# A change to a kernel

A Trainium2 kernel in raw Bass. Each change is traced through the code before it is run; then its result is given, and at the end why.

## The inputs

The reference program's inputs, by name, type and shape:

~~~text
x: float32 [4, 512, 512]
fside_BxSxS_0: float32 [4, 512, 512]
cond_512: float32 [4, 128]
L0_cond_w: float32 [512]
L0_cond_u: float32 [512]
L0_ffn_rms_weight: float32 [512]
L0_ffn_router_w: float32 [512, 8]
L0_ffn_w_gate: float32 [8, 512, 256]
L0_ffn_w_up: float32 [8, 512, 256]
L0_ffn_w_down: float32 [8, 256, 512]
L0_ffn_sw_gate: float32 [512, 256]
L0_ffn_sw_up: float32 [512, 256]
L0_ffn_sw_down: float32 [256, 512]
L1_cond_w: float32 [512]
L1_cond_u: float32 [512]
L1_ffn_gate_w: float32 [32, 512]
L1_ffn_w1: float32 [32, 512, 352]
L1_ffn_w2: float32 [32, 352, 512]
L1_ffn_w3: float32 [32, 512, 352]
L1_ffn_sw1: float32 [512, 704]
L1_ffn_sw2: float32 [704, 512]
L1_ffn_sw3: float32 [512, 704]
~~~

## The kernel

This version passes the check below. Parts that the changes do not touch are left out, as marked.

~~~python
from contextlib import ExitStack
import concourse.bass as bass
from concourse import mybir
P = 128
T = 2048
D = 512
NT = T // P
ROWS = T + 512
CAP = 512
F32 = mybir.dt.float32
F16 = mybir.dt.float16
I32 = mybir.dt.int32
# ... lines 13 to 26 left out
R0, S1, R1, NBLK = 16, 55, 87, 215
BATCHES = ((0, 0), (0, 1), (0, 2), (0, 3), (1, 2), (1, 3), (1, 0), (1, 1))
KX = 16
def kind(n):
    if n < R0:
        return "shared", 0, n
    if n < S1:
        return "routed", 0, n - R0
    if n < R1:
        return "shared", 1, n - S1
    return "routed", 1, n - R1
def finished(n):
    what, l, j = kind(n)
    if what == "shared" and l == 1:
        return S1 + j // 2, j % 2 == 0, j % 2 == 1
    return (n if n < S1 else n - 16), True, True
def xslot(n):
    what, l, j = kind(n)
# ... lines 45 to 50 stand in the diff
        for c in range(3):
            out.append((0, e, c * 1024, 1024, e * 3072 + c * 1024, "pool" if 3 <= len(out) < 14 else "dve"))
    for m, e in enumerate([32, 33] + list(range(32))):
        for c in range(4):
            pool = c % 2 == 1 if m < 2 else m < SLOTS1
            out.append((1, e, c * 1088, 1088, (m % SLOTS1) * 4352 + c * 1088, "pool" if pool else "dve"))
    return out
PIECES = pieces()
def place1(e):
    return ((e + 2 if e < 32 else e - 32) % SLOTS1) * 4352
def low_count(k):
    who = PIECES[k][5]
    return who, sum(p[5] == who for p in PIECES[:k + 1])
def gate_step(i):
    return min(i + 5, 17)
def stages():
    done = dict(load=0, hi=0, lo=0)
# ... lines 68 to 72 left out
    def splits(n, low=True):
        for _ in range(n):
            if done["hi"] < done["load"]:
                yield "w_hi", done["hi"]
                done["hi"] += 1
                if low:
                    yield from low_half()
# ... lines 80 to 83 left out
    def weights(n, upto):
        for _ in range(n):
            yield from loads(2, upto)
            yield from splits(1)
            yield from loads(2, upto)
# ... lines 89 to 91 left out
    yield from loads(2, 27)
# ... lines 93 to 97 left out
    def second_half(u, piece=()):
# ... lines 99 to 105 left out
        yield from piece
# ... lines 107 to 116 left out
    def next_half():
# ... lines 118 to 121 left out
        if second:
            yield from second_half(u)
# ... lines 124 to 133 left out
    for s in range(19):
        now = [i for i in range(NT) if gate_step(i) == s]
        turned = [i for i in range(NT) if gate_step(i) + 1 == s]
        b = s - 7
        if s >= 14:
            yield from loads(2, 27)
        for g in range(3):
            if s == 4 * g + 10:
                yield "r_top", g
                yield "r_red", g
        for i in turned:
            yield "f_hi", i
# ... lines 146 to 158 left out
        for i in turned:
            yield "f_lo", i
            yield "row", i
            yield "x_turn", i
        for i in range(3, NT):
            if min(i + 2, 15) == s:
                yield "x_load", i
        for i in range(NT):
            if min(i + 4, 16) == s:
                yield "f_tanh", i
        if s < 16:
            yield from second_half(s, low_half() if s >= 5 else ())
        if b >= 0:
            yield "gu_pe", b
        for i in turned:
            yield "f_turn", i
            yield "logit", i
        if b >= 0:
            yield "gu", b
        if b >= 1:
            yield "x2_load", b - 1
            yield "h_turn", b - 1
# ... lines 181 to 188 left out
        if s < 14:
            yield from loads(2, 27)
        if s < 3 or s >= 15:
            yield from splits(2 if s >= 15 else 1)
        elif s >= 4:
            yield from splits(1, low=False)
        if b >= 2:
            yield "down", b - 2
        if s == 2:
            yield "dummies", 0
    yield "r_top", 3
    yield "r_red", 3
    yield "gu_pe", 12
    yield "r_pos", 3
    yield "r_wts", 3
    yield from loads(2, 27)
    yield "table0", 0
    for j in range(3):
        yield "gather", R0 + j
    for j in range(-4, NB0 + 2):
        n = R0 + j
        if n >= R0 and n + 3 < S1:
            yield "gather", n + 3
        if R0 <= n + 2 < S1:
            yield "x_turn", n + 2
        if 12 < n < S1:
            yield "gu_pe", n
        yield from turn_made()
        if n < R0:
            yield from weights(2, 27)
        if j >= -2 and ((j + 2) * 32 // 42 != (j + 1) * 32 // 42 or j >= 39):
            yield from next_half()
        if n < S1:
            yield "gu", n
        if n > R0 - 2:
            yield from after_half()
        if n - 1 < R0:
            yield "x2_load", n - 1
        if n - 1 < S1:
            yield "h_turn", n - 1
        if n - 2 < S1:
            yield "down", n - 2
        if j >= 37:
            yield "y_load", j - 37
    while half[0] < 64:
        yield from next_half()
        yield from after_half()
# ... lines 236 to 271 stand in the diff
                if 0 <= slot - 1 - 2 * (4 * g + 6) < 6:
                    yield "hot_pe", 6 * g + slot - 1 - 2 * (4 * g + 6)
# ... lines 274 to 281 stand in the diff
            for g in range(4):
                if h == 1 and s == 4 * g + 4:
                    yield "r_top", 4 + g
                if h == 0 and s == 4 * g + 5:
                    yield "r_red", 4 + g
                if h == 1 and s == 4 * g + 5:
                    yield "r_wts", 4 + g
# ... lines 289 to 313 stand in the diff
        if 0 <= j - 1 < NB1:
            yield "h_turn", n - 1
        if 0 <= j - 2 < NB1:
            yield "down", n - 2
        if j >= 3:
            ready = 63 + 4 * ((j - 5) // 4) if j >= 5 else 59
            yield from weights(2 if j < 12 else 1, min(ready, len(PIECES)))
    yield "end", 0
def outputs():
    had, out = {}, []
    for n in range(NBLK):
        o, _, last = finished(n)
        if last:
            how = "add" if n >= R1 else "store"
            had[how, o % 4] = had.get((how, o % 4), 0) + 1
            out.append((how, had[how, o % 4]))
    return out
OUT = outputs()
def build(nc, xtok, fT, cst, svec, cond, rout, gatew, W0, W1, Y1):
    with ExitStack() as ctx:
        ctx.enter_context(nc.allow_low_precision(reason="sums of at most 16 ones are exact in float16"))
        def sb(name, shape, dt=F32):
            return ctx.enter_context(nc.sbuf_tensor(name, shape, dt))
        def sem(name):
            return ctx.enter_context(nc.semaphore(name))
        X = [nc.dram_tensor(f"xrows{l}", [ROWS, D + 32 * l], F32, kind="Internal").ap() for l in range(2)]
        SL = nc.dram_tensor("slots0", [NB0 * P, D], F32, kind="Internal").ap()
        Y0 = nc.dram_tensor("y0rows", [T, D], F32, kind="Internal").ap()
        BASE = nc.dram_tensor("base1", [1024, D], F32, kind="Internal").ap()
        Y = [Y0, Y1]
        WD = [W0, W1]
        psG = [[ctx.enter_context(nc.psum_tensor(f"psG{a}{c}", [P, 512], F32)) for c in range(2)] for a in range(2)]
        psX = ctx.enter_context(nc.psum_tensor("psX", [P, 512], F32))
        psH = ctx.enter_context(nc.psum_tensor("psH", [P, 512], F32))
        psO = [ctx.enter_context(nc.psum_tensor(f"psO{a}", [P, 512], F32)) for a in range(2)]
        C = sb("C", [P, 528])
        ident, iota, U32f, dconst, tid = C[:, 0:128], C[:, 128:256], C[:, 256:384], C[:, 384:512], C[:, 512:528]
# ... lines 351 to 356 stand in the diff
        rmsw = sb("rmsw", [P, 4])
        rw = [sb("rw0", [P, 4, 8]), sb("rw1", [P, 4, 32])]
        dec = sb("dec", [P, 2, 4, 4])
        dcm = sb("dcm", [P, 2, 4, 4])
        dcg = sb("dcg", [P, 2, 4, 4])
        cs = sb("cs", [P, 8, 8])
        Whi = sb("Whi", [P, 9 * 3072], F16)
        Wlo = sb("Wlo", [P, 9 * 3072], F16)
        ST = [sb(f"ST{i}", [P, 1088]) for i in range(2)]
        K = [sb(f"wkK{i}", [P, 512]) for i in range(2)]
        EK = sb("wkEK", [P, 512])
        EU = [sb(f"wkEU{i}", [P, 512]) for i in range(2)]
        EKV = sb("wkEKV", [P, 512])
        FD = [sb(f"wkFD{i}", [P, 512]) for i in range(2)]
        FN = [sb(f"wkFN{i}", [P, 512]) for i in range(2)]
        RT = [sb(f"RT{i}", [P, 4, 512]) for i in range(2)]
        HT32 = sb("HT32", [P, 512])
        cnd = HT32[:, :].rearrange("p (b k) -> p b k", b=4)
        sm = sb("sm", [P, NT, 4])
        XSp = [sb(f"XSp{i}", [P, 2, 512], F16) for i in range(4)]
        XG = [sb(f"XG{i}", [P, D + 32]) for i in range(3)]
        zero, squares = XG[0], XG[2]
        XR = [sb(f"XR{i}", [P, 512])[:, :] for i in range(4)] + [XG[i][:, 0:512] for i in range(2)]
# ... lines 380 to 383 left out
        HS = [sb(f"HS{i}", [P, 2, 384], F16) for i in range(2)]
# ... lines 385 to 395 left out
        mask = sb("mask", [P, 4, 32], F16)
        mred = sb("mred", [P, 32], F16)
        macc = [sb(f"macc{i}", [P, 32], F16) for i in range(5)]
# ... lines 399 to 409 left out
        le = sb("le", [P, 39, 8], F16)
        wk0 = sb("wk0", [P, NT, 2])
        sl0 = sb("sl0", [P, 2 * NT], U32)
        def pair(ap):
            return ap.rearrange("p (a r n) -> p a r n", a=2, r=4)
        AB = [[pair(RT[1][:, i, :].bitcast(F16)) for i in range(2)],
# ... lines 416 to 418 left out
        d_const, d_zero = sem("d_const"), sem("d_zero")
        d_k = [sem(f"d_k{i}") for i in range(2)]
        d_x = [sem(f"d_x{i}") for i in range(6)]
        d_y = [sem(f"d_y{i}") for i in range(6)]
        d_pick = [sem(f"d_pick{i}") for i in range(2)]
        d_x2 = [sem(f"d_x2{i}") for i in range(4)]
        d_w = [sem(f"d_w{i}") for i in range(2)]
        d_g = [sem(f"d_g{i}") for i in range(3)]
        d_t = [sem(f"d_t{i}") for i in range(4)]
        d_row = [sem(f"d_row{i}") for i in range(6)]
        d_gatew = [sem(f"d_gatew{i}") for i in range(2)]
        d_base = [sem(f"d_base{i}") for i in range(2)]
        d_back = [sem(f"d_back{i}") for i in range(8)]
        d_store = [sem(f"d_store{i}") for i in range(4)]
        d_add = [sem(f"d_add{i}") for i in range(4)]
        s_zero, s_c16, s_cs0, s_cs1, s_dec, s_one, s_gain, s_exw, s_half, s_rms, s_rw = (sem(n) for n in (
            "s_zero", "s_c16", "s_cs0", "s_cs1", "s_dec", "s_one", "s_gain", "s_exw", "s_half", "s_rms", "s_rw"))
        (k_ekr, k_eu, k_min, k_ekv, k_fd, k_fn, k_gd, k_gn, k_sd, k_sn, k_den, k_euv, k_max, k_num, k_rec, k_out,
         k_turned, k_rt) = (sem(n) for n in (
             "k_ekr", "k_eu", "k_min", "k_ekv", "k_fd", "k_fn", "k_gd", "k_gn", "k_sd", "k_sn", "k_den", "k_euv",
             "k_max", "k_num", "k_rec", "k_out", "k_turned", "k_rt"))
        f_part, f_x1, f_tanh, f_gate, f_sq, f_var, f_pow, f_turned, f_ht, f_hi, f_lo, f_lgm, f_lg = (sem(n) for n in (
            "f_part", "f_x1", "f_tanh", "f_gate", "f_sq", "f_var", "f_pow", "f_turned", "f_ht", "f_hi", "f_lo", "f_lgm", "f_lg"))
        r_sub, r_ex, r_et, r_mask, r_wd, r_red, r_pos, r_posr, r_hot, r_tab, r_idx, r_cnt, r_cni, r_exp, r_wk, r_sl = (
            sem(n) for n in ("r_sub", "r_ex", "r_et", "r_mask", "r_wd", "r_red", "r_pos", "r_posr", "r_hot", "r_tab",
# ... lines 444 to 451 stand in the diff
            return ap.to_broadcast(shape)
        def unit(n):
            l, b = BATCHES[n // 4]
            return l, b, n % 4
        def tile(f):
            return divmod(f, NT)
        def low(k):
            who, count = low_count(k)
            return (w_lov if who == "dve" else w_lop), count
        def last_pieces(n):
            what, l, j = kind(n)
            if l == 0:
                ks = range(3) if what == "shared" else range(3, 27)
            else:
                m = j % 2 if what == "shared" else 2 + j // 4
                ks = range(27 + 4 * m, 31 + 4 * m)
            return sorted({PIECES[k][5]: k for k in ks}.values())
        def spare(k):
            if k < 27:
                return None
            m = (k - 27) // 4
            if m < SLOTS1:
                return S1 - 1
            return R1 - 1 if m - SLOTS1 < 2 else R1 + 4 * (m - SLOTS1 - 2) + 3
        def bank(o):
            return 0 if S1 <= o < 71 else o % 2
        def shared_of(o):
            return o + 1 if o < R0 else o - S1 + 17
        def routed_of(o):
            return o - R0 + 1 if o < S1 else o - 71 + NB0 + 1
        def landed(eng, o):
# ... lines 483 to 497 stand in the diff
            elif z < 71:
                eng.wait_ge(b_gu, S1 + 2 * (z - S1) + 2)
            else:
                eng.wait_ge(b_gu, R1 + z - 71 + 1)
        def rows_stored(f):
            return f // 6 + 1
        def k_bank(n):
            return psX if n < KX else psG[0][1]
        f_bank = [psG[0][1], psX]
        l_bank = [psG[1][1], psX]
        def k_ready(f):
            l, i = tile(f)
            return 4 * i // 16 * 4 + 4 if l == 0 else (24 + i // 4 * 4 + 4 if i < 8 else 32)
        block = ctx.enter_context(nc.Block())
        @block.sync
        def _(eng):
# ... lines 514 to 534 left out
            def k_back(i):
                eng.wait_ge(f_gate, NT + i - 8 + 1)
                eng.wait_ge(k_rt, 32)
                S.dma_start(RT[i // 4 % 2][:, i % 4, :], BASE[(i - 8) * P:(i - 7) * P, :]).then_inc(d_back[i - 8], 16)
            def x_load(f):
                if f >= 6:
                    eng.wait_ge(f_turned, f - 5)
                    eng.wait_ge(f_lo, f - 5)
# ... lines 543 to 545 left out
            def y_load(i):
# ... lines 547 to 550 left out
                if i >= 6:
                    eng.wait_ge(b_outv, shared_of(S1 + i - 6))
                S.dma_start(X1[i % 6][:, :], Y0[i * P:i * P + P, :]).then_inc(d_y[i % 6], 16)
            def x2_load(o):
                if o >= 4:
                    landed(eng, o - 4)
                S.dma_start(OB[o % 4][:, :], xtok[o * P:o * P + P, :]).then_inc(d_x2[o % 4], 16)
            def row(f):
                l, i = tile(f)
                eng.wait_ge(f_lo, f + 1)
                S.dma_start(X[l][i * P:i * P + P, 0:D],
                            place_of(i if l == 0 else S1 + i).bitcast(F32)).then_inc(d_row[f % 6], 16)
            def x_turn(z):
                if z < NT or S1 <= z < 71:
                    eng.wait_ge(f_lo, z + 1 if z < NT else NT + z - S1 + 1)
                else:
                    g = gathered(z)
# ... lines 568 to 576 stand in the diff
            def r_wts(g):
                b = g - 4
                if b < 0:
                    return
                eng.wait_ge(r_wd, b + 1)
                S.dma_start(X[1][b * 512:b * 512 + 512, D:D + 32].rearrange("(q p) e -> p q e", p=P),
                            Wd[b % 2][:, :, :]).then_inc(d_gatew[b % 2], 16)
            def w_load(k):
                l, e, c0, cw, at, who = PIECES[k]
                if k >= 2:
                    eng.wait_ge(*low(k - 2))
                S.dma_start(ST[k % 2][:, 0:cw], WD[l][e][:, c0:c0 + cw]).then_inc(d_w[k % 2], 16)
            def down(n):
                what, l, j = kind(n)
                o, first, last = finished(n)
                if what == "shared" and last:
                    i = j if l == 0 else j // 2
                    eng.wait_ge(b_outv, shared_of(o))
                    S.dma_start(Y[l][i * P:i * P + P, :], OB[o % 4][:, :]).then_inc(d_store[o % 4], 16)
                if what == "routed" and l == 0:
                    eng.wait_ge(b_outa, routed_of(o))
# ... lines 598 to 602 left out
            mine = dict(setup=setup, dummies=dummies, k_load=k_load, k_store=k_store, k_back=k_back, x_load=x_load,
                        y_load=y_load, x2_load=x2_load, row=row, x_turn=x_turn, r_wts=r_wts, w_load=w_load, down=down,
                        end=end)
            for what, n in stages():
                if what in mine:
                    mine[what](n)
        @block.gpsimd
        def _(eng):
# ... lines 611 to 626 left out
            def w_lo(k):
                l, e, c0, cw, at, who = PIECES[k]
                if who == "pool":
                    eng.wait_ge(w_hi, k + 1)
                    G.tensor_tensor(Wlo[:, at:at + cw], ST[k % 2][:, 0:cw], Whi[:, at:at + cw],
                                    ALU.subtract).then_inc(w_lop, 1)
            def gather(n):
                what, l, j = kind(n)
                g = n - R0 if l == 0 else NB0 + j
                if j == 0:
                    eng.wait_ge(r_idx, l + 1)
                    eng.wait_ge(d_zero, 16 * 12)
                    for f in range(NT * l + 10, NT * l + 16):
                        eng.wait_ge(d_row[f % 6], 16 * rows_stored(f))
                    if l == 1:
                        for o in range(2):
                            eng.wait_ge(d_gatew[o], 16 * 2)
                if g < 3:
                    eng.wait_ge(f_turned, NT)
                    eng.wait_ge(f_lo, NT)
                    eng.wait_ge(f_sq, NT)
# ... lines 648 to 655 stand in the diff
                G.indirect_dma_start(
                    out=XG[g % 3][:, 0:w], out_offset=None, in_=X[l][:, :],
                    in_offset=bass.IndirectOffsetOnAxis(ap=idx[l][:, j:j + 1], axis=0)).then_inc(d_g[g % 3], 16)
            def down(n):
                what, l, j = kind(n)
                if what == "shared" or l == 0:
                    return
                o, first, last = finished(n)
                eng.wait_ge(b_outa, routed_of(o))
                if j % 4 == 0:
                    for p in range(o - 4, o):
                        landed(eng, p)
                G.indirect_dma_start(
                    out=Y1[:, :], out_offset=bass.IndirectOffsetOnAxis(ap=idx[1][:, j:j + 1], axis=0),
                    in_=OB[o % 4][:, :], in_offset=None, compute_op=ALU.add).then_inc(d_add[o % 4], 16)
            def pick(i):
                if i == 0:
                    eng.wait_ge(r_sl, 1)
                    eng.wait_ge(k_rt, 32)
                    for o in range(S1 - 4, S1):
# ... lines 676 to 683 left out
            mine = dict(k_mul=k_mul, k_num=k_num_, f_var=f_var_, w_lo=w_lo, gather=gather, pick=pick, down=down)
            for what, n in stages():
                if what in mine:
                    mine[what](n)
        @block.scalar
        def _(eng):
            def setup(_):
                eng.wait_ge(s_cs0, 1)
                A.activation(cs[:, 1, 0:4], cs[:, 0, 0:4], ACT.Exp, scale=-1.0).then_inc(s_cs1, 1)
                eng.wait_ge(d_const, 5 * 16)
                A.activation(cs[:, 6, :], sv[:, 0:8], ACT.Exp).then_inc(s_exw, 1)
                eng.wait_ge(s_exw, 1)
                A.activation(cs[:, 7, :], cs[:, 6, :], ACT.Exp, scale=-1.0).then_inc(s_exw, 1)
            def k_exp(n):
# ... lines 698 to 703 left out
                A.activation(EK[:, :], K[n % 2][:, :], ACT.Exp).then_inc(k_ekr, 1)
                if n >= 2:
                    eng.wait_ge(k_num, n - 1)
                A.activation(EU[n % 2][:, :], K[n % 2][:, :], ACT.Exp, bias=u).then_inc(k_eu, 1)
            def k_fwd(n):
# ... lines 709 to 713 left out
                A.activation(FD[n % 2][:, 0:511], FD[n % 2][:, 0:511], ACT.Copy, scale=gain).then_inc(k_gd, 1)
                eng.wait_ge(k_fn, n + 1)
                A.activation(FN[n % 2][:, 0:511], FN[n % 2][:, 0:511], ACT.Copy, scale=gain).then_inc(k_gn, 1)
            def k_turn(n):
# ... lines 718 to 722 left out
                if n == 20:
                    eng.wait_ge(r_tab, 8)
                    for z in range(12, NT):
                        x_there(eng, z)
                        eng.wait_ge(d_row[z % 6], 16 * rows_stored(z))
                if bb >= 6:
                    eng.wait_ge(d_base[b % 2], 16)
                A.copy(RT[b % 2][:, :, c * P:c * P + P],
                       k_bank(n)[:, :].rearrange("p (q c) -> p q c", q=4)).then_inc(k_rt, 1)
            def f_tanh_(f):
                if f < NT:
                    eng.wait_ge(d_x[f % 6], 16 * (f // 6 + 1))
                    src = XR[f % 6]
                else:
                    eng.wait_ge(f_x1, f - NT + 1)
                    eng.wait_ge(f_turned, f - 5)
                    eng.wait_ge(f_lo, f - 5)
                    src = X1[(f - NT) % 6][:, :]
                    if f % 6 in (4, 5):
                        for z in (S1 - 3, S1 - 2):
                            x_there(eng, z)
                A.activation(XR[f % 6], src, ACT.Tanh, scale=0.5).then_inc(f_tanh, 1)
            def f_sq_(f):
                eng.wait_ge(f_gate, f + 1)
                if f >= 1:
                    eng.wait_ge(f_sq, f)
                A.activation(squares[:, 0:512], XR[f % 6], ACT.Square, accum_out=sm[:, f, 0:1]).then_inc(f_sq, 1)
            def f_hi_(f):
                l, i = tile(f)
                z = f if l == 0 else S1 + i
                if l == 0:
# ... lines 754 to 761 stand in the diff
                eng.wait_ge(f_turned, f + 1)
                if f >= 1:
                    eng.wait_ge(f_lgm, f)
                A.copy(HT32[:, :], f_bank[tile(f)[0]][:, :]).then_inc(f_ht, 1)
            def r_top(g):
                l, b = divmod(g, 4)
                E, K_ = EXPERTS[l], TOPK[l]
                eng.wait_ge(r_sub, g + 1)
                A.activation(ex[:, :, 0:E], ex[:, :, 0:E], ACT.Exp).then_inc(r_ex, 1)
                if l == 0:
                    A.activation(et[:, :, 0:K_], et[:, :, 0:K_], ACT.Exp).then_inc(r_et, 1)
            def w_hi_(k):
                l, e, c0, cw, at, who = PIECES[k]
                st, hi = ST[k % 2][:, 0:cw], Whi[:, at:at + cw]
                eng.wait_ge(d_w[k % 2], 16 * (k // 2 + 1))
                if spare(k) is not None:
                    eng.wait_ge(b_down, spare(k) + 1)
                if l == 0 and k == 0:
                    eng.wait_ge(s_rms, 1)
                if l == 0 and c0 < 2048:
                    for h in range(2):
                        q = c0 // 512 + h
                        dst = (st if who == "pool" else hi)[:, h * 512:h * 512 + 512]
                        op = A.activation(dst, st[:, h * 512:h * 512 + 512], ACT.Copy, scale=rmsw[:, q:q + 1])
                else:
                    op = A.activation(st if who == "pool" else hi, st, ACT.Copy, scale=WS)
                if who == "pool":
                    op.then_inc(w_scl, 1)
                    eng.wait_ge(w_scl, low_count(k)[1])
# ... lines 791 to 796 stand in the diff
                eng.wait_ge(b_gu, n + 1)
                if n >= 2:
                    eng.wait_ge(b_ht, n - 1)
                A.activation(H32[a][:, 0:F], psG[a][0][:, 0:F], ACT.Tanh, scale=0.5 * UN).then_inc(b_tanh, 1)
            def h_turn(n):
                a, w = n % 2, NKS[kind(n)[1]] * P
                eng.wait_ge(b_ht, n + 1)
                if n >= 2:
                    eng.wait_ge(b_down, n - 1)
                A.copy(HS[a][:, 0, 0:w], psH[:, 0:w]).then_inc(b_hshi, 1)
            def down(n):
                what, l, j = kind(n)
                if what == "shared":
                    return
                o, first, last = finished(n)
                eng.wait_ge(b_down, n + 1)
                landed(eng, o - 4)
                scale = UN
                if l == 1:
                    eng.wait_ge(b_wsl, j + 1)
# ... lines 817 to 823 stand in the diff
                    mine[what](n)
        @block.vector
        def _(eng):
            links = [0]
            def after(op):
                links[0] += 1
                op.then_inc(v_link, 1)
                eng.wait_ge(v_link, links[0])
            def setup(_):
                V.memset(zero[:, :], 0.0).then_inc(s_zero, 1)
                V.memset(ones16[:, :], 1.0)
                V.memset(ones[:, :], 1.0)
                V.memset(half[:, :], -0.5).then_inc(s_half, 1)
                for h in H32:
                    V.memset(h[:, :], 0.0)
# ... lines 839 to 844 stand in the diff
                                       in1=bc(sv[:, 16:20].unsqueeze(2), [P, 4, 8]), op0=ALU.mult,
                                       op1=ALU.mult).then_inc(s_rw, 1)
                eng.wait_ge(s_cs1, 1)
                after(V.tensor_scalar(cs[:, 2, 0:4], cs[:, 1, 0:4], 1.0, None, ALU.add))
                after(V.reciprocal(cs[:, 3, 0:4], cs[:, 2, 0:4]))
                after(V.tensor_scalar(cs[:, 4, 0:4], cs[:, 3, 0:4], 0.5, 0.5, ALU.mult, ALU.add))
                after(V.tensor_scalar(cs[:, 5, 0:4], cs[:, 3, 0:4], 0.1, 0.4, ALU.mult, ALU.add))
                eng.wait_ge(s_exw, 2)
                for l in range(2):
                    for c in range(4):
                        V.tensor_scalar(dec[:, l, c, :], cs[:, 4, 0:4], cs[:, 7, 4 * l + c:4 * l + c + 1], None,
                                        ALU.mult).then_inc(s_dec, 1)
                eng.wait_ge(s_dec, 8)
                V.tensor_scalar(dcm[:, :, :, :], dec[:, :, :, :], -1.0, 1.0, ALU.mult, ALU.add).then_inc(s_one, 1)
                eng.wait_ge(s_one, 1)
                V.scalar_tensor_tensor(out=dcg[:, :, :, :], in0=dec[:, :, :, :], scalar=1.0, in1=dcm[:, :, :, :],
                                       op0=ALU.add, op1=ALU.mult).then_inc(s_gain, 1)
# ... lines 862 to 931 left out
            def f_lo_(f):
                l, i = tile(f)
                z = f if l == 0 else S1 + i
                at = place_of(z)
                eng.wait_ge(f_hi, f + 1)
                V.scalar_tensor_tensor(out=at[:, 512:1024], in0=XR[f % 6], scalar=sm[:, f, 2:3] if l == 0 else XS,
                                       in1=at[:, 0:512], op0=ALU.mult, op1=ALU.subtract).then_inc(f_lo, 1)
# ... lines 939 to 950 left out
            def r_top(g):
# ... lines 952 to 1023 left out
            def hots(l, h):
# ... lines 1025 to 1028 left out
                elif l == 1:
                    eng.wait_ge(b_down, S1)
                else:
                    x_there(eng, 12 + h)
                    eng.wait_ge(d_row[h], 16 * rows_stored(12 + h))
# ... lines 1034 to 1041 left out
            def hot(h):
# ... lines 1043 to 1077 left out
            def table1(_):
                eng.wait_ge(r_tab, 8 + 24)
                rows(1, psO[1][:, 0:NB1], idt)
            def w_lo(k):
# ... lines 1082 to 1084 left out
                eng.wait_ge(w_hi, k + 1)
# ... lines 1086 to 1095 left out
            def weight(n):
                j = n - R1
                g, e = NB0 + j, j // 4
                eng.wait_ge(d_g[g % 3], 16 * (g // 3 + 1))
                if j >= 8:
                    eng.wait_ge(b_outa, g - 7)
                V.tensor_copy(WSL[:, n % 8:n % 8 + 1], XG[g % 3][:, D + e:D + e + 1]).then_inc(b_wsl, 1)
            def gu(n):
                l, a = kind(n)[1], n % 2
                F = INNER[l]
                g, u = (psG[a][0][:, 0:F], psG[a][0][:, F:2 * F]) if l == 0 else (psG[a][0][:, 0:F], psG[a][1][:, 0:F])
                H = H32[a][:, 0:F]
                eng.wait_ge(b_tanh, n + 1)
                V.scalar_tensor_tensor(out=H, in0=H, scalar=1.0, in1=g, op0=ALU.add, op1=ALU.mult).then_inc(b_sil, 1)
                eng.wait_ge(b_sil, n + 1)
                V.scalar_tensor_tensor(out=H, in0=H, scalar=0.5 * XS * UN * UN, in1=u, op0=ALU.mult,
                                       op1=ALU.mult).then_inc(b_h, 1)
            def h_turn(n):
                a, w = n % 2, NKS[kind(n)[1]] * P
                eng.wait_ge(b_hshi, n + 1)
                V.tensor_tensor(HS[a][:, 1, 0:w], psH[:, 0:w], HS[a][:, 0, 0:w], ALU.subtract).then_inc(b_hslo, 1)
            def down(n):
                what, l, j = kind(n)
                o, first, last = finished(n)
                if what == "routed" or not last:
                    return
                eng.wait_ge(b_down, n + 1)
# ... lines 1123 to 1128 left out
                V.scalar_tensor_tensor(out=OB[o % 4][:, :], in0=psO[bank(o)][:, :], scalar=UN, in1=before[:, :],
                                       op0=ALU.mult, op1=ALU.add).then_inc(b_outv, 1)
            mine = dict(setup=setup, k_min=k_min_, k_fwd=k_fwd, k_bwd=k_bwd, k_den=k_den_, k_max=k_max_, k_rec=k_rec_,
                        k_out=k_out_, x_sum=x_sum, gate=gate, f_var=f_var_, f_lo=f_lo_, logit=logit, r_top=r_top, r_red=r_red_,
                        r_wts=r_wts, r_slot=r_slot, hot=hot, table0=table0, table1=table1, w_lo=w_lo, weight=weight, gu=gu,
                        h_turn=h_turn, down=down)
            for what, n in stages():
                if what in mine:
                    mine[what](n)
        @block.tensor
        def _(eng):
            columns = {}
            seen = dict(logit=0, pos=0)
            def k_turn(n):
# ... lines 1143 to 1148 left out
                if n == KX:
                    eng.wait_ge(f_ht, NT)
                for q in range(4):
                    op = M.transpose(bank_[:, q * P:q * P + P], FN[n % 2][:, q * P:q * P + P], ident)
                op.then_inc(k_turned, 1)
            def logits_free():
                if seen["logit"]:
                    eng.wait_ge(f_lg, seen["logit"])
                if seen["pos"]:
                    eng.wait_ge(r_posr, seen["pos"])
            def f_turn(f):
# ... lines 1160 to 1162 left out
                if l == 1:
                    logits_free()
                if f >= 1:
                    eng.wait_ge(f_ht, f)
                for q in range(4):
                    op = M.transpose(bx[:, q * P:q * P + P], XR[f % 6][:, q * P:q * P + P], ident)
                op.then_inc(f_turned, 1)
            def logit(f):
# ... lines 1171 to 1175 left out
                logits_free()
                for q in range(4):
                    op = M.matmul(l_bank[l][:, 0:E], HT32[:, q * P:q * P + P], rw[l][:, q, :],
# ... lines 1179 to 1181 left out
            def r_pos_(g):
# ... lines 1183 to 1187 left out
                logits_free()
                if g == 0:
                    eng.wait_ge(s_c16, 1)
                for q in range(4):
                    outp = psl[:, q * E:q * E + E]
                    op = M.matmul(outp, U16[:, :], mask[:, q, 0:E], start=True, stop=(q == 0 and b == 0))
                    for r in range(q):
                        op = M.matmul(outp, ones16[:, :], mask[:, r, 0:E], start=False, stop=(r == q - 1 and b == 0))
                    if b:
                        op = M.matmul(outp, ones16[:, :], macc[b][:, 0:E], start=False, stop=True)
                op.then_inc(r_pos, 1)
                seen["pos"] += 1
            def hots(l, h, out):
                A16, B16 = AB[l][h % 2][:, 0], AB[l][h % 2][:, 1]
                n, last = out.shape[1], (7, 23)[l]
                eng.wait_ge(r_hot, 8 * l + h + 1)
                for r in range(4):
                    op = M.matmul(out, A16[:, r, :], B16[:, r, 0:n], start=(h == 0 and r == 0),
                                  stop=(h == last and r == 3))
                op.then_inc(r_tab, 1)
            def hot_pe(h):
                if h == 0:
                    eng.wait_ge(b_outa, NB0)
                hots(1, h, psO[1][:, 0:NB1])
            def table0(_):
                logits_free()
                M.matmul(l_bank[0][:, 0:8], ones16[:, :], macc[4][:, 0:8], start=True, stop=True).then_inc(r_cnt, 1)
# ... lines 1215 to 1220 stand in the diff
                hx = XSp[xslot(n) % 4]
                x_there(eng, xslot(n))
                if n >= 2:
                    eng.wait_ge(b_h, n - 1)
                for k in last_pieces(n):
                    eng.wait_ge(*low(k))
                if n == R0:
                    eng.wait_ge(r_exp, 1)
                if n == S1:
                    eng.wait_ge(k_rt, 32)
                    eng.wait_ge(r_idx, 1)
                if what == "routed" and l == 0:
                    r = M.value_load(ebi[0:1, j:j + 1], min_val=0, max_val=7)
                    def w(half_, off, width):
                        return half_[:, bass.ds(r * 3072 + off, width)]
                else:
                    at = 8 * 3072 if l == 0 else place1(32 + j % 2 if what == "shared" else j // 4)
# ... lines 1238 to 1244 left out
                for q in range(4):
                    off = q * 2 * F
                    for x, half_ in ((0, Whi), (0, Wlo), (1, Whi)):
                        first, last = q == 0 and x == 0 and half_ is Whi, q == 3 and x == 1
                        for o, c, nn in outs:
                            op = M.matmul(o, hx[:, x, q * P:q * P + P], w(half_, off + c, nn), start=first, stop=last)
                op.then_inc(b_gu, 1)
            def h_turn(n):
                a = n % 2
                eng.wait_ge(b_h, n + 1)
                if n >= 1:
                    eng.wait_ge(b_hslo, n)
                for q in range(NKS[kind(n)[1]]):
                    op = M.transpose(psH[:, q * P:q * P + P], H32[a][:, q * P:q * P + P], ident)
                op.then_inc(b_ht, 1)
            def down(n):
                what, l, j = kind(n)
                NK, a = NKS[l], n % 2
                o, first, last = finished(n)
                eng.wait_ge(b_hslo, n + 1)
                if first:
                    before = o - 1 if S1 < o < 71 or o == S1 else o - 2
                    if o == 71:
                        eng.wait_ge(r_idx, 2)
                    elif before >= 0 and (before < R0 or S1 <= before < 71):
                        eng.wait_ge(b_outv, shared_of(before))
                    elif before >= 0:
                        eng.wait_ge(b_outa, routed_of(before))
                off0 = 8 * INNER[l]
                for q in range(NK):
                    for x, half_ in ((0, Whi), (0, Wlo), (1, Whi)):
                        op = M.matmul(psO[bank(o)][:, :], HS[a][:, x, q * P:q * P + P],
                                      columns[n](half_, off0 + q * 512, 512),
                                      start=(q == 0 and x == 0 and half_ is Whi and first),
# ... lines 1279 to 1285 stand in the diff
def kernel(**inputs):
    import numpy as np
    import concourse.bacc as bacc
    from concourse.bass_utils import run_bass_kernel_spmd
    f = {k: np.asarray(v) for k, v in inputs.items()}
    x = np.ascontiguousarray(f["x"].reshape(2048, 512))
    fT = np.ascontiguousarray(f["fside_BxSxS_0"].reshape(2048, 512).T)
    cst = np.zeros((128, 528), np.float32)
    p = np.arange(128)
    cst[:, 0:128] = np.eye(128)
    cst[:, 128:256] = p[None, :]
    cst[:, 256:384] = p[:, None] < p[None, :]
    cst[:, 384:512] = 2049 + 128 * (p[None, :] % 4) + p[:, None]
    cst[:, 512:528] = 128 * np.arange(16)[None, :] + p[:, None] + 1
    def cols(v):
        return v.reshape(4, 128).T
    svec = np.ascontiguousarray(np.concatenate(
# ... lines 1303 to 1306 left out
    def pack(gate, up, downw, nk):
        e, _, F = gate.shape
        gu = np.concatenate([gate, up], axis=2).reshape(e, 4, 128, 2 * F).transpose(0, 2, 1, 3).reshape(e, 128, 8 * F)
# ... lines 1310 to 1312 left out
        return np.ascontiguousarray(np.concatenate([gu, dp], axis=2))
# ... lines 1314 to 1331 left out
~~~

## The check

Each version is built for the chip and then run in the instruction-level simulator with its race detector on. The run must end, and the outputs must be finite and agree with the reference within bounds. A version can fail by a data race, a semaphore race, a deadlock, NaN or inf, wrong values, a read of memory that it has not written, or a refusal by the build. The simulator fills memory that was never written with NaN and refuses most reads of bytes that still belong to an earlier tile.

## Change 1, to the kernel above

~~~diff
--- before.py
+++ after.py
@@ -45,6 +45,10 @@
     if l == 0:
         return n
     return S1 + j // 2 if what == "shared" else 71 + j
+def by_pe(z):
+    return z >= 71 and (z < 71 + 12 or (z - 71) % 2 == 1)
+def turns(z):
+    return sum(by_pe(y) for y in range(z + 1)), sum(not by_pe(y) for y in range(z % 4, z + 1, 4))
 def pieces():
     out = []
     for e in (8, 0, 1, 2, 3, 4, 5, 6, 7):
@@ -236,36 +240,34 @@
     yield from turn_made()
     for i in range(2):
         yield "pick", i
+    for i in range(2):
+        yield "y_load", 2 + i
     yield from weights(4, 51)
     yield "x_sum", 0
     yield "f_tanh", NT
-    for s in range(NT + 3):
+    def shared(b, what):
+        if 0 <= b < 32:
+            yield what, S1 + b
+    for s in range(18):
         f = NT + s
         if 1 <= s <= NT:
-            yield "f_hi", f - 1
             yield "f_turn", f - 1
         if s < NT:
             yield "gate", f
-        if 1 <= s <= NT:
-            yield "f_lo", f - 1
-            yield "row", f - 1
-            yield "x_turn", S1 + s - 1
+            yield "f_hi", f
+            yield "f_lo", f
+            yield "row", f
+            yield "x_turn", S1 + s
         if s + 2 < NT:
             yield "pick", s + 2
-        if 4 <= s + 2 < NT:
-            yield "y_load", s + 2
         if s < 8:
             yield "k_back", s + 8
         for h in (0, 1):
-            b = 2 * (s - 2) + h
-            n = S1 + b
+            b = 2 * (s - 3) + h
             slot = 2 * s + h
-            if 0 <= b < 32:
-                yield "gu_pe", n
-            if 0 <= b - 1 < 32:
-                yield "h_turn", n - 1
-            if 0 <= b < 32:
-                yield "gu", n
+            yield from shared(b, "gu_pe")
+            yield from shared(b - 1, "h_turn")
+            yield from shared(b, "gu")
             if h == 1 and 1 <= s <= NT:
                 yield "logit", f - 1
             for g in range(3):
@@ -274,8 +276,9 @@
             for g in range(4):
                 if h == 1 and s == 4 * g + 5:
                     yield "r_pos", 4 + g
-            if 0 <= b - 2 < 32:
-                yield "down", n - 2
+            yield from shared(b - 2, "down")
+            if h == 0 and 4 <= s + 2 < NT:
+                yield "y_load", s + 2
             if h == 1 and s + 1 < NT:
                 yield "x_sum", s + 1
                 yield "f_tanh", f + 1
@@ -289,25 +292,40 @@
                     yield "r_slot", g
                 if g < 3 and 0 <= slot - 2 * (4 * g + 6) < 6:
                     yield "hot", 6 * g + slot - 2 * (4 * g + 6)
-                if g == 3 and h == 1 and s == 17:
-                    for q in range(6):
-                        yield "hot", 18 + q
-                        yield "hot_pe", 18 + q
-                    yield "table1", 0
-                    for j in range(3):
-                        yield "gather", R1 + j
         yield from weights(2 if s < 4 else 1, 51)
-    for n in (R1, R1 + 1):
-        yield "x_turn", xslot(n)
+    for h in (0, 1):
+        b = 30 + h
+        for q in range(18 + 3 * h, 21 + 3 * h):
+            yield "hot", q
+        yield from shared(b, "gu_pe")
+        yield from shared(b - 1, "h_turn")
+        for q in range(18 + 3 * h, 21 + 3 * h):
+            yield "hot_pe", q
+        if h == 1:
+            yield "table1", 0
+            for j in range(3):
+                yield "gather", R1 + j
+        yield from shared(b, "gu")
+        yield from shared(b - 2, "down")
+    yield from shared(31, "h_turn")
+    yield from shared(30, "down")
+    yield from shared(31, "down")
+    def turn(n):
+        if n < NBLK:
+            yield ("turn" if by_pe(xslot(n)) else "x_turn"), xslot(n)
+    def ahead(n):
+        if n + 3 < NBLK:
+            yield "gather", n + 3
+        for m in (n + 1, n + 2):
+            if m < NBLK and by_pe(xslot(m)) == (m == n + 1):
+                yield from turn(m)
+        if n + 1 < NBLK:
+            yield "weight", n + 1
+    yield from turn(R1)
     yield "weight", R1
     for j in range(NB1 + 2):
         n = R1 + j
-        if n + 3 < NBLK:
-            yield "gather", n + 3
-        if n + 2 < NBLK:
-            yield "x_turn", xslot(n + 2)
-        if n + 1 < NBLK:
-            yield "weight", n + 1
+        yield from ahead(n)
         if n < NBLK:
             yield "gu_pe", n
             yield "gu", n
@@ -351,6 +369,7 @@
         iota16 = sb("iota16", [P, 128], F16)
         U16 = sb("U16", [P, 128], F16)
         ones16 = sb("ones16", [P, 128], F16)
+        ident16 = sb("ident16", [P, 128], F16)
         ones = sb("ones", [P, 8])
         half = sb("half", [P, 1])
         sv = sb("sv", [P, 20])
@@ -444,8 +463,8 @@
                              "r_idx", "r_cnt", "r_cni", "r_exp", "r_wk", "r_sl"))
         v_link = sem("v_link")
         w_scl, w_hi, w_lov, w_lop = (sem(n) for n in ("w_scl", "w_hi", "w_lov", "w_lop"))
-        b_wsl, b_gu, b_tanh, b_sil, b_h, b_ht, b_hshi, b_hslo, b_down, b_outv, b_outa = (sem(n) for n in (
-            "b_wsl", "b_gu", "b_tanh", "b_sil", "b_h", "b_ht", "b_hshi", "b_hslo",
+        b_turned, b_x, b_wsl, b_gu, b_tanh, b_sil, b_h, b_ht, b_hshi, b_hslo, b_down, b_outv, b_outa = (sem(n) for n in (
+            "b_turned", "b_x", "b_wsl", "b_gu", "b_tanh", "b_sil", "b_h", "b_ht", "b_hshi", "b_hslo",
             "b_down", "b_outv", "b_outa"))
         V, A, G, S, M = nc.vector, nc.scalar, nc.gpsimd, nc.sync, nc.tensor
         def bc(ap, shape):
@@ -483,15 +502,26 @@
             how, count = OUT[o]
             eng.wait_ge((d_store if how == "store" else d_add)[o % 4], 16 * count)
         def place_of(z):
-            if z < 12 or S1 <= z < 71:
+            if z < 12:
                 return XSp[(z + 2) % 4][:, :, :].rearrange("p x c -> p (x c)")
             if z < NT:
                 return RT[1][:, z - 12, :].bitcast(F16)
+            if S1 <= z < 71:
+                return XG[2][:, 0:512].bitcast(F16)
             return XG[gathered(z) % 3][:, 0:512].bitcast(F16)
         def gathered(z):
             return z - R0 if z < S1 else z - 71 + NB0
         def x_there(eng, z):
-            eng.wait_ge(d_t[z % 4], 16 * (z // 4 + 1))
+            pe, dma = turns(z)
+            if by_pe(z):
+                eng.wait_ge(b_x, pe)
+            else:
+                eng.wait_ge(d_t[z % 4], 16 * dma)
+        def x_read(eng, z):
+            if by_pe(z):
+                eng.wait_ge(b_turned, turns(z)[0])
+            else:
+                x_there(eng, z)
         def x_free(eng, z):
             if z < S1:
                 eng.wait_ge(b_gu, z + 1)
@@ -568,9 +598,8 @@
                     eng.wait_ge(d_g[g % 3], 16 * (g // 3 + 1))
                 if z >= 4:
                     x_free(eng, z - 4)
-                if 2 <= z < 14 or S1 + 2 <= z < 73:
-                    f = z - 2 if z < 14 else NT + z - 2 - S1
-                    eng.wait_ge(d_row[f % 6], 16 * rows_stored(f))
+                if 2 <= z < 14:
+                    eng.wait_ge(d_row[(z - 2) % 6], 16 * rows_stored(z - 2))
                     x_there(eng, z - 2)
                 S.dma_start_transpose(XSp[z % 4][:, :, :].rearrange("p x (q c) -> p (x q) c", q=4),
                                       place_of(z)).then_inc(d_t[z % 4], 16)
@@ -648,8 +677,9 @@
                 if NB0 <= g < NB0 + 3:
                     eng.wait_ge(f_turned, 2 * NT)
                     eng.wait_ge(f_lo, 2 * NT)
+                    x_there(eng, 70)
                 if g >= 3:
-                    x_there(eng, xslot(n - 3 if n >= R1 + 3 or l == 0 else S1 - 3 + j))
+                    x_read(eng, xslot(n - 3 if n >= R1 + 3 or l == 0 else S1 - 3 + j))
                 if g >= NB0 + 3:
                     eng.wait_ge(b_wsl, g - NB0 - 2)
                 w = D + 32 * l
@@ -754,8 +784,13 @@
                     eng.wait_ge(f_pow, f + 1)
                 else:
                     eng.wait_ge(f_gate, f + 1)
-                if 2 <= z < 12 or z >= S1:
+                if 2 <= z < 12:
                     x_free(eng, z - 2)
+                if z == S1:
+                    x_there(eng, S1 - 1)
+                if z > S1:
+                    eng.wait_ge(d_row[(f - 1) % 6], 16 * rows_stored(f - 1))
+                    x_there(eng, z - 1)
                 A.activation(place_of(z)[:, 0:512], XR[f % 6], ACT.Copy,
                              scale=sm[:, f, 2:3] if l == 0 else XS).then_inc(f_hi, 1)
             def f_turn(f):
@@ -791,6 +826,10 @@
                     A.copy(hi, st).then_inc(w_hi, 1)
                 else:
                     op.then_inc(w_hi, 1)
+            def turn(z):
+                eng.wait_ge(b_turned, turns(z)[0])
+                x_free(eng, z - 4)
+                A.copy(XSp[z % 4][:, :, :].rearrange("p x c -> p (x c)"), psX[:, :].bitcast(F16)).then_inc(b_x, 1)
             def gu(n):
                 l, a = kind(n)[1], n % 2
                 F = INNER[l]
@@ -817,7 +856,7 @@
                     scale = WSL[:, n % 8:n % 8 + 1]
                 A.activation(OB[o % 4][:, :], psO[bank(o)][:, :], ACT.Copy, scale=scale).then_inc(b_outa, 1)
             mine = dict(setup=setup, k_exp=k_exp, k_fwd=k_fwd, k_turn=k_turn, f_tanh=f_tanh_, f_sq=f_sq_,
-                        f_hi=f_hi_, f_turn=f_turn, r_top=r_top, w_hi=w_hi_, gu=gu, h_turn=h_turn,
+                        f_hi=f_hi_, f_turn=f_turn, r_top=r_top, w_hi=w_hi_, turn=turn, gu=gu, h_turn=h_turn,
                         down=down)
             for what, n in stages():
                 if what in mine:
@@ -839,6 +878,7 @@
                 eng.wait_ge(d_const, 5 * 16)
                 V.tensor_scalar(rmsw[:, :], sv[:, 16:20], WS, None, ALU.mult).then_inc(s_rms, 1)
                 V.tensor_copy(iota16[:, :], iota)
+                V.tensor_copy(ident16[:, :], ident)
                 V.tensor_copy(U16[:, :], U32f).then_inc(s_c16, 1)
                 V.tensor_reduce(cs[:, 0, 0:4], cnd[:, :, :], AX_X, ALU.add).then_inc(s_cs0, 1)
                 V.scalar_tensor_tensor(out=rw[0][:, :, :], in0=rw[0][:, :, :], scalar=1.0 / XS,
@@ -1215,6 +1255,18 @@
                 eng.wait_ge(r_cni, 1)
                 for h in range(8):
                     hots(0, h, l_bank[0][:, 0:NB0])
+            def turn(z):
+                g, count = gathered(z), turns(z)[0]
+                eng.wait_ge(d_g[g % 3], 16 * (g // 3 + 1))
+                if count == 1:
+                    logits_free()
+                    eng.wait_ge(s_c16, 1)
+                else:
+                    eng.wait_ge(b_x, count - 1)
+                for q in range(8):
+                    op = M.transpose(psX[:, :].bitcast(F16)[:, q * P:q * P + P], place_of(z)[:, q * P:q * P + P],
+                                     ident16[:, :])
+                op.then_inc(b_turned, 1)
             def gu_pe(n):
                 what, l, j = kind(n)
                 F, a = INNER[l], n % 2
@@ -1279,7 +1331,7 @@
                                       stop=(q == NK - 1 and x == 1 and last))
                 op.then_inc(b_down, 1)
             mine = dict(k_turn=k_turn, f_turn=f_turn, logit=logit, r_pos=r_pos_, hot_pe=hot_pe, table0=table0,
-                        gu_pe=gu_pe, h_turn=h_turn, down=down)
+                        turn=turn, gu_pe=gu_pe, h_turn=h_turn, down=down)
             for what, n in stages():
                 if what in mine:
                     mine[what](n)
~~~

### Trace

1. Hunks in order.
 - `by_pe`/`turns` give each slot z a route and counts.
 - Stage list: `y_load` 2+i is added before layer 1; the layer-1 loop becomes 18 steps with `b = 2 * (s - 3) + h`; `f_hi`/`f_lo`/`row`/`x_turn` move to the step of `gate`; `y_load` moves inside h == 0; a tail holds hot 18 to 23, `table1` and the first gathers; `ahead` issues gather, turn and weight.
 - `ident16` (256 bytes a partition) and semaphores `b_turned`, `b_x` are added.
 - `place_of` for 55..70 becomes XG[2]; `x_there`, `x_read`, `x_turn`, `gather` and `f_hi` change their waits.
 - Scalar `turn` copies psX to XSp; tensor `turn` makes eight fp16 transposes into psX.

2. XG[2] as row staging. Who used it last? Layer 0 gathers g = 0..38; slot 2 last holds g = 38, which is z = 54. `if z == S1: x_there(eng, S1 - 1)` gives `turns(54)` DMA count = 2,6,...,54 = 14, so d_t[2] >= 224. For z = 56, `f_hi` waits on d_row of f-1 and `x_there(55)`: both readers of XG[2]. At z = 70 it is the same. `f_lo` follows `f_hi` through its semaphore. The layer 1 gather g = 41 reuses slot 2 after `x_there(eng, 70)` and the d_row waits at j == 0. XR[4] and XR[5] are XG[0] and XG[1], which are separate. Ordered.

3. XSp in layer 1. `x_turn(55)` writes XSp[3] after `x_free(51)`, b_gu >= 52. XSp is no longer staging, so dropping the d_row wait for 55..72 matches. `f_hi` z needs x_turn z-1, which needs gu of tile z-5; at step s that is tile s-5, yielded at step s-2. No cycle.

4. The tensor turn. z = 71: count 1, `logits_free()` covers the last readers of psX as logits; HT32 was copied before the logits could be computed from it. ident16 is written before the instruction carrying `s_c16` on the same engine, beside iota16. Eight [128,128] fp16 outputs fill 2048 bytes, one bank, even unit-step runs, which the Trainium skill's PSUM page calls right for 2-byte transposes. For count 2 on, `b_x >= count-1` frees psX. Scalar waits b_turned, then `x_free(z-4)`. The block order (x q) equals the DMA transpose's layout.

5. Routes in the last phase. z = 71..82 use the tensor engine, 83 the DMA, 84 the tensor engine. `ahead(n)` turns n+1 if by_pe and n+2 if not; `turn(R1)` starts z = 71. For n with slot 81: n+1 = 82 by tensor, n+2 = 83 by DMA. Each slot is handled once. Gather n+3 waits `x_read` of n, whose read is already yielded. At z = 83 the DMA count is taken over y = 3,7,... with PE slots skipped on both sides. Closed.

6. Tail hots. DVE hot 20 may need r_tab from hot_pe 18, yielded later. Does PE reach it? Before it stand gu_pe 30 (b_h for block 29, gu 29 from step 17) and h_turn 29 (b_hslo for 28, done). Neither needs DVE work after hot 20. For hot 23 and hot_pe 21: gu_pe 31 needs b_h for block 29, h_turn 30 needs gu 30; both earlier. No deadlock. psO[1] is free of shared blocks as `bank` gives 0.

7. `y_load` inside h == 0. s = 4 gives i = 6, waiting `b_outv` >= shared_of(55) = 17, raised by down of block b = 1. That is yielded at s = 4, h = 1, after this wait. Is it a cycle? Between them PE needs gu_pe 3 (x_turn 56, issued at s = 1), DVE needs b_down and the landed stores of earlier tiles. Sync has nothing pending in between that they need; r_wts and w_load come later. It stalls without deadlock. The same shape holds at s = 13, i = 15.

8. The added `yield "y_load", 2 + i`. Were loads 2 and 3 missing? The layer 0 loop is `for j in range(-4, NB0 + 2)` with `if j >= 37: yield "y_load", j - 37`. NB0 is defined in left-out lines; S1 - R0 = 39, `le` has 39 rows, and down(n-2) must reach S1-1, so NB0 = 39. Then j = 37, 38, 39, 40 yield y_load 0, 1, 2, 3. The old layer 1 loop started at i = 4 (`4 <= s + 2`), consistent with that. The diff leaves the j >= 37 line alone and the new loop also starts at 4. So y_load 2 and 3 are issued twice.

9. What orders the second pair? For i = 2, the printed wait `if i >= 6` does not apply. First call: `S.dma_start(X1[2][:, :], Y0[256:384])`, d_y[2] += 16. Second call: the same destination and semaphore, before any x_sum of layer 1. Lines 547 to 550 are left out; waits there for Y0 or the old owner of X1 would be the same on both calls, and nothing printed waits for d_y[2] on sync between them. The Trainium skill's DMA page says two DMAs on one queue are not ordered in their writes; only the completion semaphore orders them. So X1[2] has two unordered writes, and X1[3] likewise.

10. Consequences downstream. x_sum(2) is in left-out lines; a wait of 16 on d_y[2] can be met by a mixture of the two DMAs' increments, with the second still writing X1[2] during the read. After both, d_y[2] is 32, so a wait of 32 for tile 8 would pass before y_load 8 has landed. This is a semaphore race as well, but it is met at the later wait; the overlapping writes come earlier.

11. Weighing. The new staging in XG[2], the psX route and the reordered waits close by steps 2 to 7. The duplicated loads of tiles 2 and 3 are plain from the loop bounds and lie on every schedule. The forecast is a data race on X1[2] when the second load is issued, with a semaphore race on d_y[2] as the runner-up. What remains open is only the left-out part of y_load.

Verdict before the run: it fails with a data race (chance of passing: 10 in 100).

### Result

The version failed with a data race.

~~~text
RaceCondition: Single-core race (core 0)
WRITE(wkEU0) without proper synchronization with prior op WRITE(wkEU0) that updates d_y2 to 16, but this WRITE only waited on d_y2 >= 0. Both are SDMA packets (numbered per (queue, engine) ring, over the whole run, in the order their producers registered them): prior is packets on HWDGE queue of SP (qSPDynamicHW) engines 0,1,2,3,4,5,6,7,8,9,10,11,12,13,14,15 (#237 on engine 0); current is packets on HWDGE queue of SP (qSPDynamicHW) engines 0,1,2,3,4,5,6,7,8,9,10,11,12,13,14,15 (#240 on engine 0): same ring (engine 0), but no packet from #237 up to (not including) #240 carries DMB or WB, and a  [cut]
Prior Instruction I-615 :  SP DMACopy out=[dt.float32@wkEU0_set:[[512, 128], [1, 512]]] in=[dt.float32@y0rows_set+131072:[[512, 128], [1, 512]]] queue=qSPDynamicHW mode=Copy oob_is_err=True cce_op=AluOpType.bypass single_packet=False ant_dge_precooked=True  update:S[d_y2]+=16
Current Instruction I-619 :  SP DMACopy out=[dt.float32@wkEU0_set:[[512, 128], [1, 512]]] in=[dt.float32@y0rows_set+131072:[[512, 128], [1, 512]]] queue=qSPDynamicHW mode=Copy oob_is_err=True cce_op=AluOpType.bypass single_packet=False ant_dge_precooked=True  update:S[d_y2]+=16
~~~

## Trying a fix

Steps 8 and 9 found it: I-615 and I-619 are the two y_load 2 copies. Offset 131072 is 256 rows of 512, wkEU0 is thus X1[2], and the current write waited on d_y2 >= 0. Removing the added loop also removes the duplicate y_load 3.

~~~diff
--- before.py
+++ after.py
@@ -241,6 +241,4 @@
     for i in range(2):
         yield "pick", i
-    for i in range(2):
-        yield "y_load", 2 + i
     yield from weights(4, 51)
     yield "x_sum", 0
~~~

Layer 0 still issues y_load 0 to 3 and the new loop issues 4 to 15, so each tile is loaded once and the d_y counts match again. The patch adds no wait and no space. The risk is a fault hidden behind the early stop: the XG[2] staging, the psX transposes or the tail order. Their waits close on the printed lines, so a pass is likely. Chance of passing: 82 in 100.

The patched version passed the check.

The pass confirms that deleting the added loop cures the fault; it was not run on a chip. It adds no wait and gives up only the repeated loads. "Their waits close on the printed lines" is too strong: the bodies of `x_sum` and `r_slot` and part of `y_load` are left out, and so is the wait behind "the `d_y` counts match again". No run tested each of the other hunks alone.

## Why change 1 failed

The Trainium skill's page on DMA gives the rule: two DMAs through the same engine are not ordered in their writes, and only a wait on the first one's completion semaphore orders them. Before the change no such wait was needed here, because the layer 0 loop stopped at tile 3 and the layer 1 loop began at tile 4.

The two writes carry the same bytes, so the overlap alone need not harm a chip. The extra 16 on `d_y[2]` could: a wait for 32 at tile 8 would be met before that load lands. That wait stands in left-out lines, and `y_load` 8 is issued about a step before `x_sum` 8, so harm is possible but not settled, and not run.

The trace in hindsight. The forecast before the first run was right. Steps 8 and 9 decided it. Two side statements are false. Step 3 says the d_row wait was dropped "for 55..72"; the old test `S1 + 2 <= z < 73` covers 57..72. Step 6 says gu_pe 30 needs "b_h for block 29"; `eng.wait_ge(b_h, n - 1)` there asks for block 28. Neither changes its step's finding. Step 6 on the hot buffers and steps 8 to 10 on NB0, `y_load` and `x_sum` rested partly on left-out lines; the message settles the repeated load and the missing wait for tile 2. The surplus counts on `d_y[2]` go with the repeated load. The patched version keeps the staging, the turns and the late `y_load`, and passed the check.

To carry over. When a change moves or adds prefetches in a schedule, list every index that the preceding loop and the following loop issue, and check that each load occurs once; a repeated DMA issued with nothing that proves the first one complete is unordered with it, and it adds counts to the semaphore that later waits must allow for.
